# A change to a kernel

A Trainium2 kernel in Tile for eight cores. Each change is traced through the code before it is run; then its result is given, and at the end why.

## The inputs

From the reference program:

~~~python
kernel_name = 'mk_macaron_d1_jaxref_r4_9c28f5'
~~~

The reference program's inputs, by name, type and shape, before any split over the cores:

~~~text
L0_attn_x: bfloat16 [2, 2048, 256]
L0_attn_Wq: bfloat16 [256, 256]
L0_attn_Wk: bfloat16 [256, 256]
L0_attn_Wv: bfloat16 [256, 256]
L0_attn_bv: bfloat16 [256]
L0_attn_Wo: bfloat16 [256, 256]
L0_attn_bo: bfloat16 [256]
L0_ffn_W_fc: bfloat16 [1024, 256]
L0_ffn_W_proj: bfloat16 [256, 1024]
~~~

## The kernel

This version passes the check below.

~~~python
import ml_dtypes
import numpy as np
import concourse.bass as bass
from concourse import mybir
BF = mybir.dt.bfloat16
F32 = mybir.dt.float32
OP = mybir.AluOpType
ACT = mybir.ActivationFunctionType
AX = mybir.AxisListType
GB = 3
E = 256
NF = 1024
EPS = 1e-5
EXP_SCALE = 0.25
def input_shard_spec():
    return {}
def _spike_thresholds():
    beta, thr, steps = 0.9, 1.0, 5
    def count(y):
        m, n = 0.0, 0
        for _ in range(steps):
            reset = 1.0 if m > thr else 0.0
            m = beta * m + y - reset * thr
            n += 1 if m > thr else 0
        return n
    out = []
    for k in range(steps):
        lo, hi = 0.0, 4.0
        for _ in range(200):
            mid = 0.5 * (lo + hi)
            if count(mid) > k:
                hi = mid
            else:
                lo = mid
        out.append(float(lo))
    return out
def _rope_tables():
    h = np.arange(128) % 8
    inv = 1.0 / 10000.0 ** ((2 * h).astype(np.float64) / 16.0)
    tab = np.zeros((8, 128, 2, 2, 128), np.float32)
    for r in range(8):
        for hf in range(2):
            pos = 1024 * hf + 128 * r + np.arange(128)
            ang = (pos[None, :].astype(np.float32) * inv[:, None].astype(np.float32)).astype(np.float64)
            tab[r, :, hf, 0, :] = np.cos(ang)
            tab[r, :, hf, 1, :] = np.sin(ang)
    return tab.reshape(8 * 128, 512)
def kernel(tc, ins, outs):
    nc = tc.nc
    THR = _spike_thresholds()
    x_d, wq_d, wk_d, wv_d = ins["L0_attn_x"], ins["L0_attn_Wq"], ins["L0_attn_Wk"], ins["L0_attn_Wv"]
    bv_d, wo_d, bo_d = ins["L0_attn_bv"], ins["L0_attn_Wo"], ins["L0_attn_bo"]
    wfc_d, wpj_d = ins["L0_ffn_W_fc"], ins["L0_ffn_W_proj"]
    out_d = outs[0]
    rope_d = nc.inline_tensor(_rope_tables(), name="rope_tab")
    ident_d = nc.inline_tensor(np.eye(128).astype(ml_dtypes.bfloat16), name="ident_tab")
    pid = nc.sync.partition_id()
    import contextlib
    es = contextlib.ExitStack()
    with es:
        cst = es.enter_context(tc.tile_pool(name="cst", bufs=1))
        wk = es.enter_context(tc.tile_pool(name="wk", bufs=3))
        pp = es.enter_context(tc.tile_pool(name="pp", bufs=6))
        ps_s = es.enter_context(tc.tile_pool(name="ps_s", bufs=2, space=bass.MemoryType.PSUM))
        ps_a = es.enter_context(tc.tile_pool(name="ps_a", bufs=1, space=bass.MemoryType.PSUM))
        ps_m = es.enter_context(tc.tile_pool(name="ps_m", bufs=7 - 2 * GB, space=bass.MemoryType.PSUM))
        xs = {}
        for b in range(2):
            for hf in range(2):
                xs[b, hf] = cst.tile([128, E], BF, name=f"x_{b}_{hf}")
        def load_x(b, hf):
            nc.sync.dma_start(out=xs[b, hf][:], in_=x_d[b, bass.ds(pid * 128 + 1024 * hf, 128), :])
        ident = cst.tile([128, 128], BF, name="ident")
        wfc = cst.tile([128, 8, E], BF, name="wfc")
        wpj = cst.tile([128, 2, NF], BF, name="wpj")
        wqkv = cst.tile([128, 3, 2, E], BF, name="wqkv")
        rope = cst.tile([128, 2, 2, 128], F32, name="rope")
        wo = cst.tile([128, 2, E], BF, name="wo")
        bvr = cst.tile([1, E], BF, name="bvr")
        bo_t = cst.tile([128, E], BF, name="bo_t")
        bo10 = cst.tile([128, E], F32, name="bo10")
        x10 = {k: cst.tile([128, E], F32, name=f"x10_{k[0]}_{k[1]}") for k in xs}
        nc.scalar.dma_start(out=ident[:], in_=ident_d[:, :])
        nc.scalar.dma_start(out=wfc[:, 0:4, :], in_=wfc_d[0:512, :].rearrange("(t p) e -> p t e", p=128))
        load_x(0, 0)
        nc.sync.dma_start(out=wfc[:, 4:8, :], in_=wfc_d[512:1024, :].rearrange("(t p) e -> p t e", p=128))
        for t in range(2):
            nc.sync.dma_start(
                out=wpj[:, :, 512 * t : 512 * t + 512],
                in_=wpj_d[:, 512 * t : 512 * t + 512].rearrange("(t p) e -> p t e", p=128),
            )
            if t == 0:
                load_x(0, 1)
        for i, w in enumerate((wq_d, wk_d, wv_d)):
            nc.sync.dma_start(out=wqkv[:, i, :, :], in_=w[:, :].rearrange("(t p) e -> p t e", p=128))
        nc.sync.dma_start(
            out=rope[:].rearrange("p a b c -> p (a b c)"), in_=rope_d[bass.ds(pid * 128, 128), :]
        )
        nc.sync.dma_start(out=bvr[:], in_=bv_d[:].rearrange("(o e) -> o e", o=1))
        nc.sync.dma_start(out=wo[:], in_=wo_d[:, :].rearrange("(t p) e -> p t e", p=128))
        nc.sync.dma_start(out=bo_t[:], in_=bo_d[:].rearrange("(o e) -> o e", o=1).to_broadcast([128, E]))
        load_x(1, 0)
        load_x(1, 1)
        mhalf = cst.tile([128, 1], F32, name="mhalf")
        nc.gpsimd.memset(mhalf[:], -0.5)
        nthr = cst.tile([128, 5], F32, name="nthr")
        for k in range(5):
            nc.gpsimd.memset(nthr[:, k : k + 1], -THR[k])
        twohalf = cst.tile([128, 1], F32, name="twohalf")
        nc.gpsimd.memset(twohalf[:], 2.5)
        es.enter_context(tc.manual_schedule())
        full_cols = [0]
        tail = [False]
        idle = [True]
        cool = [0]
        bank_free = [0.0]
        LAST = (1, 1)
        qkr, vr, orv, gat = {}, {}, {}, {}
        for b in range(2):
            for hf in range(2):
                qkr[b, hf] = cst.tile([128, 8, 256], BF, name=f"qkr_{b}_{hf}")
                vr[b, hf] = cst.tile([16, 8, 2, 128], BF, name=f"vr_{b}_{hf}")
                if True:
                    gat[b, hf, 0] = cst.tile([128, 8, E], BF, name=f"gat_{b}_{hf}")
                for c in range(2):
                    orv[b, hf, c] = cst.tile([128, 8, 32], F32, name=f"orv_{b}_{hf}_{c}")
        vaug = {}
        for b in range(2):
            for hf in range(2):
                vaug[b, hf] = cst.tile([128, 8, 2, 32], BF, name=f"vaug_{b}_{hf}")
        for k in qkr:
            eng = nc.gpsimd if k[0] else nc.vector
            eng.memset(qkr[k][:, :, 0:128], 0.0)
            eng.memset(qkr[k][:, :, 128:256], 1.0)
        orv2 = {k: cst.tile([128, 8, 32], F32, name=f"orw_{k[0]}_{k[1]}_{k[2]}") for k in orv}
        gat2 = {k: cst.tile([128, 8, E], BF, name=f"gaw_{k[0]}_{k[1]}") for k in gat}
        flg = cst.tile([128, 8], F32, name="flg")
        safe = cst.tile([128, 1], F32, name="safe")
        ones = cst.tile([128, 1], F32, name="ones")
        nc.gpsimd.memset(ones[:], 1.0)
        flag_i = cst.tile([1, 1], mybir.dt.int32, name="flag_i")
        spread_sum = cst.tile([128, 4, 32], F32, name="spread_sum")
        nc.gpsimd.memset(spread_sum[:], 0.0)
        shared = [t[:] for g in (qkr, vr, orv, gat, orv2, gat2) for t in g.values()] + [flg[:]]
        cc = None
        sem_i = [0]
        def next_sem():
            s = cc.sems[sem_i[0]]
            sem_i[0] += 1
            return s
        front_mode = [0]
        def scratch(dt, cols):
            n = 2048 // (4 if dt == F32 else 2)
            if front_mode[0] is not None:
                front_mode[0] += 1
                if front_mode[0] % 3:
                    return ps_s.tile([128, GB * n], dt, tag="s", name="psb")
            return ps_m.tile([128, n], dt, tag="m", name="pm")
        accs = ps_a.tile([128, 2, 256], F32, tag="acc", name="accs")
        wfcT = cst.tile([128, 2, NF], BF, name="wfcT")
        wpjT = cst.tile([128, 8, E], BF, name="wpjT")
        wqk = cst.tile([128, 2, 2, 2, 128], BF, name="wqk")
        wv = cst.tile([128, 2, 2, 128], BF, name="wv")
        woT = cst.tile([128, 2, E], BF, name="woT")
        woc = cst.tile([128, 2, 2, 128], BF, name="woc")
        bv_t = cst.tile([128, 2], F32, name="bv_t")
        bvp = cst.tile([1, 2, 128], BF, name="bvp")
        one = cst.tile([1, 1], BF, name="one")
        def w_fc(hh):
            ps = scratch(BF, 1024)
            for eh in range(2):
                for f in range(4):
                    o = (eh * 4 + f) * 128
                    nc.tensor.transpose(ps[:, o : o + 128], wfc[:, 4 * hh + f, 128 * eh : 128 * eh + 128], ident[:])
            nc.scalar.copy(wfcT[:, 0, 512 * hh : 512 * hh + 512], ps[:, 0:512])
            (nc.scalar.copy if hh else nc.vector.tensor_copy)(wfcT[:, 1, 512 * hh : 512 * hh + 512], ps[:, 512:1024])
        def w_pj(hh):
            ps = scratch(BF, 1024)
            for f in range(4):
                for dh in range(2):
                    o = (f * 2 + dh) * 128
                    ft = 4 * hh + f
                    nc.tensor.transpose(ps[:, o : o + 128], wpj[:, dh, 128 * ft : 128 * ft + 128], ident[:])
            src = ps[:, 0:1024].rearrange("p (t e) -> p t e", t=4)
            nc.vector.tensor_copy(wpjT[:, 4 * hh : 4 * hh + 4, :], src)
        def w_qkv(i):
            ps = scratch(BF, 512)
            for eh in range(2):
                for hh in range(2):
                    o = (eh * 2 + hh) * 128
                    nc.tensor.transpose(ps[:, o : o + 128], wqkv[:, i, hh, 128 * eh : 128 * eh + 128], ident[:])
            for eh in range(2):
                src = ps[:, eh * 256 : eh * 256 + 256]
                if i < 2:
                    src = src.rearrange("p (S u h two) -> p two u S h", S=8, u=2, two=2)
                    for par in range(2):
                        nc.scalar.copy(wqk[:, i, eh, par, :].rearrange("p (u S h) -> p u S h", u=2, S=8), src[:, par])
                else:
                    nc.scalar.copy(
                        wv[:, eh, :, :].rearrange("p u (S d) -> p u S d", S=8),
                        src.rearrange("p (S u d) -> p u S d", S=8, u=2),
                    )
        def w_bv():
            nc.vector.memset(one[:], 1.0)
            nc.vector.tensor_copy(
                bvp[:].rearrange("p u (S d) -> p u S d", S=8), bvr[:].rearrange("p (S u d) -> p u S d", S=8, u=2)
            )
            ps = scratch(F32, 2)
            for u in range(2):
                nc.tensor.matmul(ps[:, u : u + 1], bvp[:, u, :], one[:], start=True, stop=True)
            nc.vector.tensor_copy(bv_t[:], ps[:, 0:2])
        def w_o():
            wov = wo[:].rearrange("p t (S u d) -> p t u S d", S=8, u=2)
            for t in range(2):
                nc.gpsimd.tensor_copy(woc[:, t, :, :].rearrange("p u (S d) -> p u S d", S=8), wov[:, t])
            yield 1
            ps = scratch(BF, 512)
            for u in range(2):
                for t in range(2):
                    o = (u * 2 + t) * 128
                    nc.tensor.transpose(ps[:, o : o + 128], woc[:, t, u, :], ident[:])
            nc.vector.tensor_copy(woT[:].rearrange("p u e -> p (u e)"), ps[:, 0:512])
        def layer_norm(src, p0, n, out, eps, fast=False):
            rows = slice(p0, p0 + n)
            st = wk.tile([128, 6], F32, tag="st", name="st")
            mv = wk.tile([128, 2], F32, tag="mv", name="mv")
            rs = wk.tile([128, 2], F32, tag="rs", name="rs")
            xn = wk.tile([128, E], BF, tag="xn", name="xn")
            xnT = wk.tile([128, 2, 128], BF, tag="xnT", name="xnT")
            nc.vector.bn_stats(st[rows], src[rows])
            nc.vector.bn_aggr(mv[rows], st[rows])
            nc.vector.tensor_scalar_add(rs[rows, 0:1], mv[rows, 1:2], eps)
            nc.gpsimd.tensor_tensor(rs[rows, 1:2], rs[rows, 0:1], mhalf[rows], op=OP.pow)
            yield 1 if idle[0] or fast else 1.5
            nc.vector.tensor_scalar(
                xn[rows], src[rows], scalar1=mv[rows, 0:1], scalar2=rs[rows, 1:2], op0=OP.subtract, op1=OP.mult
            )
            if not (idle[0] or fast):
                yield 2
            pt = scratch(BF, 256)
            for eh in range(2):
                nc.tensor.transpose(
                    pt[:, 128 * eh : 128 * eh + n], xn[rows, 128 * eh : 128 * eh + 128], ident[rows, rows]
                )
            nc.vector.tensor_copy(
                xnT[:, :, 0:n], pt[:, 0:256].rearrange("p (a b) -> p a b", a=2)[:, :, 0:n]
            )
            out.append(xnT)
            yield 1
        def ffn(xnT, p0, n, resid, dst, fast=False, sign_count=False):
            rows = slice(p0, p0 + n)
            h = wk.tile([128, 8, 128], BF, tag="h", name="h")
            r = wk.tile([128, 8, 128], BF, tag="r", name="r")
            for half in range(2):
                pf = scratch(F32, 512)
                for f4 in range(4):
                    ft = half * 4 + f4
                    for eh in range(2):
                        nc.tensor.matmul(
                            pf[:, f4 * n : f4 * n + n],
                            wfcT[:, eh, 128 * ft : 128 * ft + 128],
                            xnT[:, eh, 0:n],
                            start=eh == 0,
                            stop=eh == 1,
                        )
                full_cols[0] += 8 * n
                rr = r[:, half * 4 : half * 4 + 4, 0:n]
                hh = h[:, half * 4 : half * 4 + 4, 0:n]
                pv = pf[:, 0 : 4 * n].rearrange("p (a b) -> p a b", a=4)
                if idle[0]:
                    nc.scalar.activation(rr, pv, ACT.Relu)
                    (nc.gpsimd if sign_count else nc.vector).tensor_mul(hh, rr, rr)
                else:
                    nc.vector.tensor_scalar_max(rr, pv, 0.0)
                    nc.vector.tensor_mul(hh, rr, rr)
                yield 1
            if not idle[0]:
                yield 1
            py = scratch(F32, 512)
            for ft in range(8):
                nc.tensor.matmul(
                    py[rows, 0:E], h[:, ft, 0:n], wpjT[:, ft, :], start=ft == 0, stop=ft == 7
                )
                full_cols[0] += E
                if ft == 3 and not idle[0]:
                    yield -1
            if sign_count:
                sg = wk.tile([128, 5, E], BF, tag="sg", name="sg")
                for k in range(5):
                    nc.scalar.activation(sg[rows, k], py[rows, 0:E], ACT.Sign, bias=nthr[rows, k : k + 1])
                yield 1
                pc = scratch(F32, 512)
                for k in range(5):
                    nc.tensor.matmul(
                        pc[rows, 0:E], ident[rows, rows], sg[rows, k], start=k == 0, stop=k == 4
                    )
                nc.vector.scalar_tensor_tensor(
                    dst[rows], pc[rows, 0:E], 0.5, resid[rows], op0=OP.mult, op1=OP.add
                )
                yield 1
                return
            cur, src = resid, py
            spread = not idle[0]
            if spread:
                src = wk.tile([128, E], F32, tag="pyc", name="pyc")
                nc.vector.tensor_copy(src[rows], py[rows, 0:E])
                yield 0.5
            for k, t in enumerate(THR):
                nc.vector.scalar_tensor_tensor(
                    dst[rows], src[rows, 0:E], t, cur[rows], op0=OP.is_gt, op1=OP.add
                )
                cur = dst
                if spread and k in (1, 3):
                    yield 1.5
            yield 1.5
        x1s = {}
        staged = set()
        def stage1(b, hf, fast=False, sign_count=False):
            x = xs[b, hf]
            x1 = cst.tile([128, E], F32, name=f"x1_{b}_{hf}")
            o = []
            yield from layer_norm(x, 0, 128, o, EPS, fast)
            yield from ffn(o[0], 0, 128, x10[b, hf], x1, fast, sign_count)
            yield from layer_norm(x1, 0, 128, o, 100.0 * EPS, fast)
            xnT = o[1]
            t1 = wk.tile([128, 2, 2, 128], BF, tag="t1", name="t1")
            t2 = wk.tile([128, 2, 2, 128], BF, tag="t2", name="t2")
            qks = wk.tile([128, 2, 2, 128], BF, tag="qks", name="qks")
            pt = scratch(F32, 512)
            cool[0] = 0 if fast else 2
            full_cols[0] += 1024
            for par in range(2):
                for i in range(2):
                    c = (par * 2 + i) * 128
                    for eh in range(2):
                        nc.tensor.matmul(
                            pt[:, c : c + 128], wqk[:, i, eh, par, :], xnT[:, eh, :], start=eh == 0, stop=eh == 1
                        )
            for k, tt in enumerate((t1, t2)):
                tab = rope[:, hf, k, :].unsqueeze(1).to_broadcast([128, 4, 128])
                nc.vector.tensor_mul(
                    tt[:].rearrange("p a i t -> p (a i) t"), pt[:, 0:512].rearrange("p (a t) -> p a t", a=4), tab
                )
            nc.vector.tensor_sub(qks[:, 0], t1[:, 0], t2[:, 1])
            nc.vector.tensor_add(qks[:, 1], t1[:, 1], t2[:, 0])
            sem = next_sem()
            inc = 0
            for rep in range(2):
                for u in range(2):
                    g = 32 * (2 * rep + u)
                    inc += cc.remote_dma_broadcast_einops(
                        qkr[b, hf][g : g + 16, :, :],
                        qks[64 * u : 64 * u + 64, :, :, :].rearrange("p a i t -> p a (i t)"),
                        remote_sem=sem,
                        rearrange="R (S h) a f -> S (a h) R f",
                        sizes={"h": 8, "a": 2},
                    )
            yield 1
            pv = scratch(F32, 256)
            vs = wk.tile([128, 2, 128], BF, tag="vs", name="vs")
            for u in range(2):
                for eh in range(2):
                    nc.tensor.matmul(
                        pv[:, u * 128 : u * 128 + 128], wv[:, eh, u, :], xnT[:, eh, :], start=eh == 0, stop=eh == 1
                    )
            for u in range(2):
                if idle[0]:
                    nc.scalar.activation(
                        vs[:, u, :], pv[:, u * 128 : u * 128 + 128], ACT.Identity, bias=bv_t[:, u : u + 1]
                    )
                else:
                    nc.vector.tensor_scalar_add(vs[:, u, :], pv[:, u * 128 : u * 128 + 128], bv_t[:, u : u + 1])
            inc += cc.remote_dma_broadcast_einops(
                vr[b, hf][:], vs[:], remote_sem=sem, rearrange="R (S d) u f -> S d R u f"
            )
            cc.wait_inc(sem, inc, acquire=[qkr[b, hf][:], vr[b, hf][:]])
            nc.gpsimd.tensor_tensor(x1[:], x1[:], bo10[:], op=OP.add)
            x1s[b, hf] = x1
            yield 3
            pvt = scratch(BF, 256)
            for j in range(8):
                for u in range(2):
                    c = (j * 2 + u) * 16
                    nc.tensor.transpose(pvt[:, c : c + 16], vr[b, hf][0:16, j, u, :], ident[0:16, 0:16])
            nc.vector.tensor_copy(
                vaug[b, hf][:, :, :, 0:16], pvt[:, 0:256].rearrange("p (j u d) -> p j u d", j=8, u=2)
            )
            staged.add((b, hf))
        SAFE = 1e15
        def check_rows(rd, den):
            nc.gpsimd.tensor_tensor(spread_sum[:], spread_sum[:], rd, op=OP.add)
            nc.gpsimd.tensor_tensor(spread_sum[:], spread_sum[:], den, op=OP.add)
        def send_flag():
            v = wk.tile([128, 128], F32, tag="viol", name="viol")
            nc.vector.tensor_single_scalar(v[:], spread_sum[:].rearrange("p a i -> p (a i)"), SAFE, op=OP.is_lt)
            nc.vector.tensor_reduce(safe[:], v[:], axis=AX.X, op=OP.min)
            sem = next_sem()
            inc = cc.remote_dma_broadcast_einops(
                flg[:].unsqueeze(2), safe[:], remote_sem=sem, repeat="R p f -> S p R f"
            )
            cc.wait_inc(sem, inc, acquire=[flg[:]])
        def read_flag():
            ps = scratch(F32, 8)
            nc.tensor.matmul(ps[0:1, 0:8], ones[:], flg[:], start=True, stop=True)
            nc.vector.tensor_reduce(flag_i[:], ps[0:1, 0:8], axis=AX.X, op=OP.min)
            return nc.values_load(flag_i[:])
        def stage2(b, hf, ns, wait=1, orv=orv, gat=gat, out_sem=None):
            p0, m = 64 * ns[0], 64 * len(ns)
            onT = wk.tile([128, 2, 128], BF, tag="onT", name="onT")
            for k, n in enumerate(ns):
                ov = orv[b, hf, n][:].rearrange("p (a x) i -> p a x i", x=2)
                rd = wk.tile([128, 4, 32], F32, tag="rd", name="rd")
                nc.vector.reciprocal(rd[:], ov[:, :, 1, :])
                if out_sem is None:
                    check_rows(rd[:], ov[:, :, 1, :])
                nc.vector.tensor_mul(
                    onT[:, :, 64 * k : 64 * k + 64].rearrange("p u (n i) -> p u n i", n=2),
                    ov[:, :, 0, :].rearrange("p (u n) i -> p u n i", u=2),
                    rd[:].rearrange("p (u n) i -> p u n i", u=2),
                )
                yield wait + 0.5 if k + 1 < len(ns) else (1 if tail[0] else 2)
            rows = slice(p0, p0 + m)
            po = scratch(F32, 256)
            for u in range(2):
                nc.tensor.matmul(po[rows, 0:E], onT[:, u, 0:m], woT[:, u, :], start=u == 0, stop=u == 1)
            x2 = wk.tile([128, E], F32, tag="x2", name="x2")
            nc.vector.scalar_tensor_tensor(
                x2[rows], po[rows, 0:E], 10.0, x1s[b, hf][rows], op0=OP.mult, op1=OP.add
            )
            o = []
            yield from layer_norm(x2, p0, m, o, 100.0 * EPS)
            if out_sem is None and (b, hf) == LAST:
                send_flag()
            ot = wk.tile([128, E], BF, tag="ot", name="ot")
            yield from ffn(o[0], p0, m, x2, x2)
            if idle[0]:
                nc.scalar.mul(ot[rows], x2[rows], 0.1)
            else:
                nc.vector.tensor_scalar_mul(ot[rows], x2[rows], 0.1)
            sem = next_sem() if out_sem is None else out_sem
            key = (b, hf, ns[0])
            inc = cc.remote_dma_broadcast_einops(gat[key][:], ot[rows], remote_sem=sem, repeat="R p f -> S p R f")
            if out_sem is not None:
                return
            cc.wait_inc(sem, inc, acquire=[gat[key][:]])
            store(key, gat)
        def store(key, gat):
            b, hf, _ = key
            nc.sync.dma_start(
                out=out_d[b, 1024 * hf : 1024 * hf + 1024, :].rearrange("(R p) e -> p R e", p=128),
                in_=gat[key][:],
            )
        def unit_groups(hf):
            k0 = 8 * hf
            bank = {}
            for u in range(2):
                bank["A", u] = [(k0, u, 0, 0)]
                bank["B", u] = [(k0 + 1, u, 1, 0), (k0 + 7, u, 7, 448)]
                bank["C", u] = [(k0 + 2, u, 2, 0), (k0 + 6, u, 6, 384)]
                bank["D", u] = [(k0 + 3, u, 3, 0), (k0 + 5, u, 5, 320)]
                bank["E", u] = [(k0 + 4, u, 4, 0)]
            dg = [[("A", 0), ("A", 1), ("B", 0)], [("B", 1), ("C", 0), ("C", 1)], [("D", 0), ("D", 1)], [("E", 0), ("E", 1)]]
            groups = [([bank[k] for k in g], True) for g in dg]
            full = [[(kb, u, 0, 0)] for kb in range(8 * hf) for u in range(2)]
            groups += [(full[i : i + GB], False) for i in range(0, len(full), GB)]
            return groups
        KR = 32
        class Unit:
            def __init__(self, k, b, hf, n):
                self.b, self.hf, self.n = b, hf, n
                self.acc = accs[:, k % 2, :]
                self.groups = unit_groups(hf)
                self.first = {0: True, 1: True}
                self.left = [sum(it[1] == u for g, _ in self.groups for bk in g for it in bk) for u in range(2)]
        def scores(un, g, fill):
            sc = ps_s.tile([128, GB * 512], F32, tag="s", name="sc")
            for _ in range(fill):
                nc.tensor.matmul(sc[:, 0:512], ident[:], wfcT[:, 0, 0:512], start=True, stop=True)
            qt = qkr[un.b, un.hf]
            used = set()
            for bi, bank in enumerate(g):
                u = bank[0][1]
                rt = u if u not in used else u + 2
                used.add(rt)
                for kb, _, S0, off in bank:
                    o = bi * 512 + off
                    nc.tensor.matmul(
                        sc[:, o : o + 64 * (8 - S0)],
                        qkr[un.b, kb // 8][32 * rt : 32 * rt + KR, kb % 8, 128:256],
                        qt[32 * rt : 32 * rt + KR, S0:8, 64 * un.n : 64 * un.n + 64],
                        start=True,
                        stop=True,
                    )
            return sc
        def expo(un, g, diag, sc):
            P = pp.tile([128, GB, 512], BF, tag="P", name="P")
            nb = len(g)
            w = 256 if g[0][0][2] == 4 else 512
            nc.scalar.activation(
                P[:, 0:nb, 0:w],
                sc[:].rearrange("p (a c) -> p a c", a=GB)[:, 0:nb, 0:w],
                ACT.Exp,
                scale=EXP_SCALE,
            )
            if diag:
                def mask(v, c):
                    nc.gpsimd.affine_select(
                        out=v, in_=v, pattern=[[0, c], [1, 64]], compare_op=OP.is_ge,
                        fill=0.0, base=64 * un.n, channel_multiplier=-1,
                    )
                mask(P[:, 0:nb, 0:64], nb)
                offs = [(bi, bk[1][3]) for bi, bk in enumerate(g) if len(bk) > 1]
                while offs:
                    bi, o = offs.pop(0)
                    c = 1
                    while offs and offs[0] == (bi + c, o):
                        offs.pop(0)
                        c += 1
                    mask(P[:, bi : bi + c, o : o + 64], c)
            return P
        def pv(un, g, P):
            for bi, bank in enumerate(g):
                for kb, u, S0, off in bank:
                    nS = 8 - S0
                    Pv = P[:, bi, off : off + 64 * nS].rearrange("p (S nh i) -> p nh S i", nh=2, i=32)
                    un.left[u] -= 1
                    for nh in range(2):
                        q = (u * 2 + nh) * 32
                        nc.tensor.matmul(
                            un.acc[q : q + 32, 32 * S0 : 256],
                            vaug[un.b, kb // 8][:, kb % 8, u, :],
                            Pv[:, nh],
                            start=un.first[u],
                            stop=un.left[u] == 0,
                            tile_position=(0, q),
                        )
                    un.first[u] = False
        def send_acc(un, orv=orv, sem=None):
            os_ = wk.tile([128, 256], F32, tag="os", name="os")
            nc.vector.tensor_copy(os_[:], un.acc)
            mine = sem is None
            sem = next_sem() if mine else sem
            key = (un.b, un.hf, un.n)
            inc = cc.remote_dma_broadcast_einops(
                orv[key][:],
                os_[:].rearrange("p (S i) -> p S i", S=8),
                remote_sem=sem,
                rearrange="R (a d) S i -> S (R d) a i",
                sizes={"a": 8, "d": 16},
            )
            if mine:
                cc.wait_inc(sem, inc, acquire=[orv[key][:]])
            return inc
        def row_maxima(b, hf, allow):
            mx = wk.tile([128, 2, 8], F32, tag="mx", name="mx")
            for u in range(2):
                rows = slice(32 * u, 32 * u + 16)
                for R in range(8):
                    full = [(0, kb) for kb in range(8)] if hf else []
                    full += [(hf, kb) for kb in range(R)]
                    runs = []
                    for kh in range(hf + 1):
                        ks = [kb for h_, kb in full if h_ == kh]
                        runs += [(kh, ks[i], len(ks[i : i + 4])) for i in range(0, len(ks), 4)]
                    runs.append((hf, R, 1))
                    pm = wk.tile([128, 5], F32, tag="pmx", name="pmx")
                    for i, (kh, kb, n) in enumerate(runs):
                        sc = ps_s.tile([128, GB * 512], F32, tag="s", name="sc")
                        nc.tensor.matmul(
                            sc[:, 0 : 128 * n],
                            qkr[b, hf][rows, R, 0:128],
                            qkr[b, kh][rows, kb : kb + n, 128:256],
                            start=True,
                            stop=True,
                        )
                        src = sc[:, 0 : 128 * n]
                        if i == len(runs) - 1:
                            dg = wk.tile([128, 128], F32, tag="dg", name="dg")
                            nc.vector.tensor_tensor(dg[:], src, allow[:], op=OP.min)
                            src = dg[:]
                        nc.vector.reduce_max(pm[:, i : i + 1], src, axis=AX.X)
                    nc.vector.reduce_max(mx[:, u, R : R + 1], pm[:, 0 : len(runs)], axis=AX.X)
            neg = wk.tile([128, 2, 8], F32, tag="neg", name="neg")
            hl = wk.tile([128, 2, 2, 8], BF, tag="hl", name="hl")
            nc.vector.tensor_scalar_mul(neg[:], mx[:], -1.0)
            nc.vector.tensor_copy(hl[:, 0], neg[:])
            nc.vector.tensor_sub(hl[:, 1], neg[:], hl[:, 0])
            for part in range(2):
                pt = scratch(BF, 128)
                mt = wk.tile([16, 128], BF, tag="mt", name="mt")
                nc.tensor.transpose(pt[0:16, 0:128], hl[:, part].rearrange("p u r -> p (u r)"), ident[:])
                nc.vector.tensor_copy(mt[:], pt[0:16, 0:128])
                for rep in range(2):
                    for u in range(2):
                        row = 32 * (2 * rep + u) + 16 + part
                        nc.sync.dma_start(out=qkr[b, hf][row : row + 1, :, 0:128], in_=mt[8 * u : 8 * u + 8, :])
        def exact_pass():
            allow = cst.tile([128, 128], F32, name="allow")
            nc.gpsimd.memset(allow[:], 3e38)
            nc.gpsimd.affine_select(
                out=allow[:], in_=allow[:], pattern=[[-1, 128]], compare_op=OP.is_ge,
                fill=-3e38, base=0, channel_multiplier=1,
            )
            for k in qkr:
                row_maxima(*k, allow)
            sem = next_sem()
            inc = 0
            for k, o in enumerate(order):
                un = Unit(k, *o)
                for g, diag in un.groups:
                    pv(un, g, expo(un, g, diag, scores(un, g, 0)))
                inc += send_acc(un, orv2, sem)
            cc.wait_inc(sem, inc, acquire=[t[:] for t in orv2.values()])
            sem = next_sem()
            inc = 0
            for b, hf in qkr:
                gen = stage2(b, hf, [0, 1], 1, orv2, gat2, sem)
                while True:
                    try:
                        next(gen)
                    except StopIteration:
                        break
                inc += 16
            cc.wait_inc(sem, inc, acquire=[t[:] for t in gat2.values()])
            for key in gat2:
                store(key, gat2)
        def w_o_job():
            yield from w_o()
        def warm(n):
            for _ in range(n):
                nc.tensor.matmul(
                    accs[:].rearrange("p a b -> p (a b)"), ident[:], wfcT[:, 0, 0:512], start=True, stop=True
                )
        ja = stage1(0, 0, True)
        jc = stage1(1, 0)
        jd = stage1(1, 1)
        jb = stage1(0, 1, True, True)
        next(ja)
        w_fc(0)
        w_fc(1)
        next(ja)
        for t in vaug.values():
            nc.gpsimd.memset(t[:], 1.0)
        cc = es.enter_context(
            tc.collective(replica_groups=[list(range(8))], shared_outs=shared, sems=22)
        )
        next(jb)
        nc.scalar.mul(x10[0, 0][:], xs[0, 0][:], 10.0)
        next(ja)
        w_pj(0)
        next(ja)
        w_pj(1)
        next(jb)
        next(ja)
        w_qkv(0)
        w_qkv(1)
        nc.scalar.activation(x10[0, 1][:], xs[0, 1][:], ACT.Identity, scale=10.0, bias=twohalf[:])
        next(ja)
        next(jb)
        next(jb)
        w_qkv(2)
        w_bv()
        next(ja)
        next(ja)
        next(jb)
        nc.scalar.mul(bo10[:], bo_t[:], 10.0)
        next(ja)
        next(jc)
        next(jb)
        next(jb)
        next(jd)
        next(jc)
        nc.scalar.mul(x10[1, 0][:], xs[1, 0][:], 10.0)
        nc.scalar.mul(x10[1, 1][:], xs[1, 1][:], 10.0)
        warm(3)
        for _ in ja:
            pass
        front_mode[0] = None
        idle[0] = False
        order = [(0, 0, 0), (0, 0, 1), (0, 1, 0), (0, 1, 1), (1, 0, 0), (1, 0, 1), (1, 1, 0), (1, 1, 1)]
        units = [Unit(k, *o) for k, o in enumerate(order)]
        steps = [(un, gi) for un in units for gi in range(len(un.groups))]
        LAG = 3
        FILL = 1000
        N = len(steps)
        stage_gens = {(0, 1): jb, (1, 0): jc, (1, 1): jd}
        starts = [
            (0, True, jb),
            (2, True, jc),
            (8, False, jd),
            (14, False, w_o_job()),
            (22, False, stage2(0, 0, [0, 1])),
            (31, False, stage2(0, 1, [0, 1])),
            (41, False, stage2(1, 0, [0, 1])),
            (52, False, stage2(1, 1, [0, 1], 50)),
        ]
        jobs = []
        scs, Ps = {}, {}
        def do_scores(i, fill=0):
            un, gi = steps[i]
            while (un.b, un.hf) not in staged:
                gen = stage_gens[un.b, un.hf]
                job = [j for j in jobs if j[2] is gen][0]
                if hold[0] not in (None, gen):
                    other = [j for j in jobs if j[2] is hold[0]][0]
                    other[2].send(None)
                    hold[0] = None
                    other[1] = False
                try:
                    d = next(gen)
                    hold[0] = gen if d < 0 else None
                except StopIteration:
                    jobs.remove(job)
                    hold[0] = None
            scs[i] = scores(un, un.groups[gi][0], fill)
        def do_pv(i):
            un, gi = steps[i]
            pv(un, un.groups[gi][0], Ps.pop(i))
            if gi == len(un.groups) - 1:
                send_acc(un)
        hold = [None]
        STEP = 1.33
        now = [0.0]
        for un, gi in steps:
            bank = un.groups[gi][0]
            cols = sum(256 if bk[0][2] == 4 else 512 for bk in bank)
            now.append(now[-1] + 0.051 + cols / 1200.0)
        now += [now[-1] + 100.0 * (k + 1) for k in range(200)]
        def run_jobs(i):
            used = False
            for want_pe in (True, False):
                for job in list(jobs):
                    ready, pe, gen = job
                    if ready > now[i] or pe != want_pe:
                        continue
                    if pe and (used or hold[0] not in (None, gen) or bank_free[0] > now[i]) and not tail[0]:
                        continue
                    used = used or pe
                    cool[0] = 0
                    try:
                        d = next(gen)
                        job[0] = now[i] + STEP * int(abs(d))
                        job[1] = d == int(d)
                    except StopIteration:
                        jobs.remove(job)
                        d = 0
                    if pe:
                        hold[0] = gen if d < 0 else None
                        bank_free[0] = now[i] + STEP * cool[0]
        do_scores(0)
        for i in range(N):
            un, gi = steps[i]
            g, diag = un.groups[gi]
            if i + 1 < N:
                fill = 0
                if True:
                    fill = max(0, -(-(FILL - full_cols[0]) // 512))
                full_cols[0] = max(0, full_cols[0] + 512 * fill - FILL)
                do_scores(i + 1, fill)
            Ps[i] = expo(un, g, diag, scs.pop(i))
            if i >= LAG and i % 2:
                do_pv(i - LAG)
                do_pv(i - LAG + 1)
            while starts and starts[0][0] <= i:
                jobs.append([now[i], starts[0][1], starts.pop(0)[2]])
            run_jobs(i)
        for i in sorted(Ps):
            do_pv(i)
        front_mode[0] = 0
        tail[0] = True
        idle[0] = True
        k = N
        while jobs:
            run_jobs(k)
            k += 1
        flag = read_flag()
        with tc.If(flag < 128):
            exact_pass()
~~~

## The check

Each version is built for the chip and then run in the instruction-level simulator with its race detector on. The run must end, and the outputs must be finite and agree with the reference within bounds. A version can fail by a data race, a semaphore race, a deadlock, NaN or inf, wrong values, a read of memory that it has not written, or a refusal by the build. The simulator fills memory that was never written with NaN and refuses most reads of bytes that still belong to an earlier tile. Tile gives a tile its slot at its first write; tiles of one tag take their slots in the order in which the code first writes them, while other ready work may be reordered; a deadlock over slots is found when the kernel is built.

## Change 1, to the kernel above

~~~diff
--- before.py
+++ after.py
@@ -235,8 +235,7 @@
             nc.vector.tensor_scalar(
                 xn[rows], src[rows], scalar1=mv[rows, 0:1], scalar2=rs[rows, 1:2], op0=OP.subtract, op1=OP.mult
             )
-            if not (idle[0] or fast):
-                yield 2
+            yield 1 if idle[0] or fast else 2
             pt = scratch(BF, 256)
             for eh in range(2):
                 nc.tensor.transpose(
@@ -639,6 +638,7 @@
         w_fc(0)
         w_fc(1)
         next(ja)
+        next(ja)
         for t in vaug.values():
             nc.gpsimd.memset(t[:], 1.0)
         cc = es.enter_context(
@@ -648,6 +648,7 @@
         nc.scalar.mul(x10[0, 0][:], xs[0, 0][:], 10.0)
         next(ja)
         w_pj(0)
+        next(jb)
         next(ja)
         w_pj(1)
         next(jb)
@@ -659,22 +660,19 @@
         next(jb)
         next(jb)
         w_qkv(2)
+        next(ja)
+        next(ja)
         w_bv()
+        nc.scalar.mul(bo10[:], bo_t[:], 10.0)
         next(ja)
         next(ja)
         next(jb)
-        nc.scalar.mul(bo10[:], bo_t[:], 10.0)
-        next(ja)
         next(jc)
         next(jb)
         next(jb)
-        next(jd)
-        next(jc)
         nc.scalar.mul(x10[1, 0][:], xs[1, 0][:], 10.0)
         nc.scalar.mul(x10[1, 1][:], xs[1, 1][:], 10.0)
         warm(3)
-        for _ in ja:
-            pass
         front_mode[0] = None
         idle[0] = False
         order = [(0, 0, 0), (0, 0, 1), (0, 1, 0), (0, 1, 1), (1, 0, 0), (1, 0, 1), (1, 1, 0), (1, 1, 1)]
@@ -747,7 +745,10 @@
                     if pe:
                         hold[0] = gen if d < 0 else None
                         bank_free[0] = now[i] + STEP * cool[0]
+        staged.add((0, 0))
         do_scores(0)
+        for _ in ja:
+            pass
         for i in range(N):
             un, gi = steps[i]
             g, diag = un.groups[gi]
~~~

### Trace

1. Hunks in order.
 - `layer_norm`: a yield now always separates the write of `xn` from its transposes (value 1 or 2).
 - Front script: three extra `next(ja)`, one extra `next(jb)`; `bo10` moves ahead of two `next(ja)`; one later `next(ja)`, one `next(jc)` and the only `next(jd)` go.
 - `for _ in ja` moves below `do_scores(0)`, and `staged.add((0, 0))` is set by hand.
 - Touched: wk tags (bufs 3), the `m` slot (7 - 2*3 = 1), the `s` slots (2), `qkr`, `vr`, `vaug`, `bo10`.

2. Does `do_scores(0)` read `qkr[0, 0]` before its wait? Stops of `ja` now: 1 pow, 2 `xn`, 3 `xnT`, 4 and 5 ffn halves, 6 thresholds, 7 pow, 8 `xn`, 9 `xnT`, 10 q/k broadcast, 11 v broadcast plus `cc.wait_inc`.
 - Calls: one before `w_fc(0)`, two before the collective (3), one before `w_pj(0)` (4), one before `w_pj(1)` (5), one after it (6), one after `x10[0, 1]` (7), two after `w_qkv(2)` (9), two after `bo10` (11).
 - Call 11 emits `cc.wait_inc(sem, inc, acquire=[qkr[b, hf][:], vr[b, hf][:]])`, ahead of the first score matmul. The hand-set `staged` is therefore true for what scores read; `vaug` is not part of that read.

3. Does each call of `ja` find its operands?
 - Call 4 needs `wfcT`: both `w_fc` precede.
 - Call 6 needs all of `wpjT` and `x10[0, 0]`: both `w_pj` and the mul precede.
 - Call 10 needs `wqk` and `cc`: `w_qkv(0)`, `w_qkv(1)` and the collective precede.
 - Call 11 needs `wv`, `bv_t`, `bo10`: `w_qkv(2)`, `w_bv()` and the moved `nc.scalar.mul(bo10...)` all precede. Its source `bo_t` is loaded by DMA near the top.

4. `jb` stops: pow, `xn`, `xnT`, half 0, half 1, signs, sum, pow, `xn`, `xnT`, q/k, v. Calls: 1 after the collective, 2 after `w_pj(0)`, 3 after `w_pj(1)`, 4 and 5 after `x10[0, 1]`, 6, 7, 8 at the end. Call 6 reads full `wpjT`; call 7 reads `x10[0, 1]`. The second pow is the last stop in front, and the job at i = 0 writes `xn`.

5. Is `vaug[0, 0]` written before `pv` reads it? The drained `ja` runs `pvt`, then the copy into `vaug`. The first `do_pv` comes at i = 3 (`i >= LAG and i % 2`). The ones columns come from the earlier gpsimd memset. Closed.

6. PSUM for the drained part: `front_mode[0] = None`, so `pvt` takes the single `m` slot, and `sc` of step 0 holds one `s` slot. No earlier scratch spans a yield: every front tile is read before its generator yields. `pvt` waits on no later instruction, so no slot cycle forms.

7. Could three `wk` slots be exceeded by the longer lives? For `rs`/`mv` the order is a, b, a2, c, b2; a, b, a2 are all finished before the end, leaving c and b2 alive. `xn` runs a, b, a2, each read at its next stop; b2 follows at i = 0 and c at i = 3. `xnT` a ends at call 5, b at jb call 5, a2 at call 11. At most two are alive together in front.

8. Does the loop stage units in time? hf 0 has 4 groups, hf 1 has 10, so (0,1) is needed at step 8.
 - `jb`: i = 0 `xn`, i = 1 `xnT` (1.331 against 1.33), i = 2 q/k, i = 4 v and wait, ready 8.034. In trip 7 `do_scores(8)` finds it unstaged, calls `next(gen)` and it ends.
 - `jc` enters at 2, runs `xn` at 3, `xnT` at 6, half 0 at 8, half 1 at 9, `py` at 12 with hold, resumed at 13. Steps 28 and 36 need `jc` and `jd`; both are in `jobs` from 2 and 8, and the `while` loop forces leftovers.
 - `jd` now makes its first move at i = 8 with `pe` False; `xs[1, 1]` and `x10[1, 1]` are already issued. Its `xn` is written at i = 10 and its transposes wait for the hold to clear.

9. Might the later `jd` leave a held `py` in the single `m` slot when `tail` begins? `jd` must be finished by step 36, and stage2(1,0) starts at 41, so only a small shift of stage2(0,1) could carry over. A held `py` at i = 55 is not shown by the printed timings. In the tail `idle` is True, so no new hold arises there.

10. Semaphores: 4 stage1, 8 `send_acc`, 4 stage2, 1 flag, 2 exact make 19 of 22. Changed `fill` only writes columns that `start=True` score matmuls overwrite or that `expo` does not read, as before; the PSUM page of the Trainium skill says a first matmul clears the bits and overwrites.

11. Weighing: nothing found reads early or holds a slot in a cycle. The riskiest new access is the score read of `qkr[0, 0]` with `ja` unfinished; the `cc.wait_inc` reached at call 11 closes it. Small doubt stays over slot timing late in the loop. A pass is expected.

Verdict before the run: it passes the check (chance of passing: 86 in 100).

### Result

The version passed the check.

## Why change 1 passed

A near version read memory that it had not written, or went out of bounds:

~~~text
concourse.bass_interp.WorkerFailure: Worker process crashed during simulation: 1 (exit code 1), 2 (exit code 1), 4 (exit code 1), 5 (exit code 1), 6 (exit code 1), 8 (exit code 1)
Worker 1 raised RuntimeError: Attempt to read data for sbuf tensor bo10_126 (id: 18) accessed memory that's uninitialized
(The other workers' errors are in this exception's `raised`, and on stderr.)
~~~

From that version to this one:

~~~diff
--- before.py
+++ after.py
@@ -664,8 +664,8 @@
         next(ja)
         w_bv()
+        nc.scalar.mul(bo10[:], bo_t[:], 10.0)
         next(ja)
         next(ja)
         next(jb)
-        nc.scalar.mul(bo10[:], bo_t[:], 10.0)
         next(jc)
         next(jb)
~~~

The place most easily broken is `nc.gpsimd.tensor_tensor(x1[:], x1[:], bo10[:], op=OP.add)` in `stage1`. Generator `ja` reaches it on its eleventh `next`. Before the change it was the ninth `next`, also in the front script; each of the two layer norms of `ja` now has one yield more.

What keeps it right is `nc.scalar.mul(bo10[:], bo_t[:], 10.0)`, now after `w_bv()` and before the tenth and eleventh `next(ja)`. The write of `bo10` is therefore traced before its first reader, and Tile makes the add wait for it.

In the near version the same line followed both of those calls and a `next(jb)`. The add was traced first, so no earlier write existed to depend on, and the later mul could only be ordered after the read. The message names `bo10_126` as read uninitialized. The reading instruction is not named, but it can only be `ja`'s add: `stage1` has the only line that reads `bo10`, and `jb`, with six calls made, had not reached its own. In the kernel before the change, `ja` had made only eight calls before the mul, and its ninth, which traces the add, came right after it.

The deciding rule comes from the code and the checker's stated behaviour: Tile derives a dependency from accesses already traced, and most reads of unwritten bytes, such as the add's read of `bo10`, are refused.

The trace in hindsight. The forecast was right. Step 3 decided it: it places call 11 after "the moved `nc.scalar.mul(bo10...)`", which is exactly the line the near version had too late. Recounted: eleven calls of `ja` in front, eight of `jb`, 4 and 10 groups, 19 of 22 semaphores, and `jb` ready at 8.034 against 7.610 in trip 7 all hold. Step 11 ranked the score read of `qkr[0, 0]` above `bo10`; the near run shows `bo10` was the place that broke. Step 9 rested on a guess about late timing, "not shown by the printed timings"; the pass settles that doubt for this schedule in the checker, and nothing about a chip, which was not run.

To carry over. When a change advances a hand-stepped generator further before some setup line, count its `next` calls to each yield and check that every tile the newly advanced piece reads, here `bo10`, is written by a line traced earlier.
